# Transformer block with linear attention, routed experts and a shared expert

A Trainium2 kernel in raw Bass, and a series of changes to it. Each change is traced through the code, then its result is given.

The kernel handles NQ = 8 chunks of Q = 4 tiles of 128 tokens, and each engine runs its own list of small functions inside one block. For each chunk, TensorE, ScalarE, VectorE and GpSimd compute normalised attention, a second normalisation and the router logits. TensorE, VectorE and GpSimd then turn counts into row positions, and GpSimd scatters the rows into `x_slots`. NG = 12 groups of expert slots are loaded by SP, multiplied on TensorE, stored to `y_slots` and gathered back, while a shared expert runs on the normalised rows. Semaphores, most of them counted per chunk or per group, order the exchanges between engines, and `link` orders dependent VectorE instructions through `dch`.

## The inputs

The reference program's inputs, by name, type and shape:

~~~text
L0_attn_x: float32 [4, 1024, 128]
L0_attn_Wq: float32 [128, 128]
L0_attn_bq: float32 [128]
L0_attn_Wk: float32 [128, 128]
L0_attn_bk: float32 [128]
L0_attn_Wv: float32 [128, 128]
L0_attn_bv: float32 [128]
L0_attn_Wo: float32 [128, 128]
L0_attn_bo: float32 [128]
L0_attn_m: float32 [16]
L0_ffn_router_w: float32 [16, 128]
L0_ffn_gate_up_proj: float32 [16, 128, 256]
L0_ffn_down_proj: float32 [16, 128, 128]
L0_ffn_shared_gate_w: float32 [512, 128]
L0_ffn_shared_up_w: float32 [512, 128]
L0_ffn_shared_down_w: float32 [128, 512]
~~~

## The kernel

This version passes the check below. Parts that the changes do not touch are left out, as marked.

~~~python
from contextlib import ExitStack
import numpy as np
import concourse.bass as bass
from concourse import mybir
ALU = mybir.AluOpType
ACT = mybir.ActivationFunctionType
AX = mybir.AxisListType
F32 = mybir.dt.float32
F32R = mybir.dt.float32r
I32 = mybir.dt.int32
P = 128
def build_block(nc, S, x, x_t, w_in, b_in, Wo, bo, m_col_in, router_t, gate_up, down, shared_gate, shared_up,
                shared_down, out):
    _, NT, D = x.shape
    HEADS = 16
    HD = D // HEADS
    _, E, F2 = gate_up.shape
    F = F2 // 2
    SF = shared_gate.shape[1]
    T = NT * P
    Q = 4
    NQ = NT // Q
    QB = S // P // Q
    KC = SF // P
    NG = -(-(NT + E - 1) // Q)
    SLOTS = NG * Q
    QKV = 3 * D
    W = D + 1
    QRING = 2
    RING = 3
    EPS = 1e-5
    YRING = 4
    REG = T + P
    KEY0 = P - 1
    FAR = float(2 ** 18)
    FLOOR = 1e-24
    TINY = 1e-30
    APART = 1e-12
    assert D == P and F == P and QB == 2 and NG == 12 and KC == 4 and NQ == 8 and E * REG < FAR
    x_slots = nc.dram_tensor("x_slots", (E * REG, W), F32, kind="Internal").ap()
    y_slots = nc.dram_tensor("y_slots", (SLOTS * P, D), F32, kind="Internal").ap()
    with ExitStack() as ctx:
        def sb(name, shape, dt=F32):
            return ctx.enter_context(nc.sbuf_tensor(name, shape, dt))
        def sem(name):
            return ctx.enter_context(nc.semaphore(name))
# ... lines 47 to 52 left out
        rs1 = sb("rs1", [P, NT])
        nm2 = sb("nm2", [P, NT])
        st2 = sb("st2", [P, NT, 6])
        mv2 = sb("mv2", [P, NT, 2])
        rs2 = sb("rs2", [P, NT])
        w_o = sb("w_o", [P, D])
        ident = sb("ident", [P, P])
        before = sb("before", [P, P])
        ones = sb("ones", [P, P])
        eps_col = sb("eps_col", [P, 1])
        zero_col = sb("zero_col", [P, 1])
        slot_col = sb("slot_col", [P, 1])
        slot_row = sb("slot_row", [P, 1])
        floor_col = sb("floor_col", [P, 1])
        floor_neg = sb("floor_neg", [P, 1])
        rwT = sb("rwT", [P, E])
        sgT = sb("sgT", [P, 2, SF], F32R)
        suT = sb("suT", [P, 2, SF], F32R)
        sdT = sb("sdT", [P, KC * D])
        w_gu = sb("w_gu", [P, E, F2])
        w_dn = sb("w_dn", [P, E, D])
        sg_act = sb("sg_act", [P, 2, 512])
        s_act = sb("s_act", [P, 2, 512])
        far = sb("far", [P, Q, E])
        place_of = sb("place_of", [P, Q, E])
        near = sb("near", [P, Q])
        hot = sb("hot", [P, NQ, E, Q])
        from_slot = sb("from_slot", [P, NQ, Q])
        y_row = sb("y_row", [P, NT], I32)
        incl = sb("incl", [P, 2, E, Q])
        offs = sb("offs", [P, E, Q])
        rank = sb("rank", [P, Q])
        run_mask = sb("run_mask", [P, E, Q])
        seen = sb("seen", [P, NQ + 1, E])
        pos = sb("pos", [P, NT], I32)
        first_row = sb("first_row", [P, E])
        e_no = sb("e_no", [P, E])
        tot_i = sb("tot_i", [P, E], I32)
        til_i = sb("til_i", [P, E], I32)
        til = sb("til", [P, E])
        til_end = sb("til_end", [P, E])
        row_a = sb("row_a", [P, E])
        last_row = sb("last_row", [P, E])
        here_e = sb("here_e", [P, E])
        past = sb("past", [P, E])
        slot_e = sb("slot_e", [P, 1])
        slot_a = sb("slot_a", [P, 1])
        used = sb("used", [P, 1])
        slot_cols = sb("slot_cols", [P, 2])
        table = sb("table", [1, 2, SLOTS], I32)
        with ExitStack() as attention:
            def sb_a(name, shape, dt=F32):
                return attention.enter_context(nc.sbuf_tensor(name, shape, dt))
# ... lines 106 to 137 left out
        bank = [ctx.enter_context(nc.psum_tensor(f"bank{i}", [P, 512], F32)) for i in range(4)]
        pair = ctx.enter_context(nc.psum_tensor("quad_banks", [P, 4, 512], F32))
        ps_hT, ps_qy, ps_vk, ps_log = bank
        ps_gT, ps_aT, ps_yg = bank[3], bank[1], bank[2]
        Y_BANK = [bank[n] for n in (1, 0, 0, 1, 0, 1, 0, 1)]
# ... lines 143 to 159 left out
        qT_mm, qT_sb, y_mm, x1_rdy = sem("qT_mm"), sem("qT_sb"), sem("y_mm"), sem("x1_rdy")
        var2, std2, rstd2, h_rdy = sem("var2"), sem("std2"), sem("rstd2"), sem("h_rdy")
        w_hi, w_lo, log_mm = sem("w_hi"), sem("w_lo"), sem("log_mm")
        hT_hi_rdy, hT_rdy = sem("hT_hi_rdy"), sem("hT_rdy")
        cnt_rdy, seen_rdy, base_mm, pos_rdy = sem("cnt_rdy"), sem("seen_rdy"), sem("base_mm"), sem("pos_rdy")
        tot_mm, cols_rdy, cols_mm, table_rdy = sem("tot_mm"), sem("cols_rdy"), sem("cols_mm"), sem("table_rdy")
        scat = [sem("scat0"), sem("scat1")]
        s_gu_mm, s_silu, s_act_rdy, s_dn_mm = sem("s_gu_mm"), sem("s_silu"), sem("s_act_rdy"), sem("s_dn_mm")
        y_free = sem("y_free")
        xg_ld = [sem(f"xg_ld{g}") for g in range(NG)]
        logit_rdy, logit_act, esc_rdy = sem("logit_rdy"), sem("logit_act"), sem("esc_rdy")
        gT_mm, gT_sb, e_gu_mm, e_silu, e_act_rdy = (
            sem("gT_mm"), sem("gT_sb"), sem("e_gu_mm"), sem("e_silu"), sem("e_act_rdy"))
        aT_mm, aT_sb, e_dn_mm, yg_rdy = sem("aT_mm"), sem("aT_sb"), sem("e_dn_mm"), sem("yg_rdy")
        y_st = [sem(f"y_st{i}") for i in range(YRING)]
        y_row_rdy = sem("y_row_rdy")
        back = [sem("back0"), sem("back1")]
        fin, out_st = sem("fin"), sem("out_st")
        block = ctx.enter_context(nc.Block())
        def tiles(c):
            return range(Q * c, Q * c + Q)
        table_cols = table[:].rearrange("o a n -> o (a n)")
        def gate_up_banks(par):
            return pair[:, 2 * par:2 * par + 2, :].rearrange("p a (b n) -> p (a b) n", b=2)
        def log_bank(c):
            return ps_vk if c in (5, 7) else ps_log
        def slot_values(which, g, engine, top):
            _, vals = nc.values_load_multi_w_load_instructions(
                table_cols[0:1, which * SLOTS + g * Q:which * SLOTS + g * Q + Q], engines=(engine,), min_val=0,
                max_val=top, skip_runtime_bounds_check_because="VectorE made them of counts and ranks in range")
            return vals
        @block.sync
        def _(sp):
            for c in range(NQ):
                sp.dma_start(xT[:, 512 * c:512 * c + 512], x_t[:, 512 * c:512 * c + 512]).then_inc(ld_xt[c], 16)
                sp.dma_start(xres[:, Q * c:Q * c + Q, :], x[:, Q * c:Q * c + Q, :]).then_inc(ld_x[c], 16)
                if c == 0:
                    sp.dma_start(b_qkv[:], b_in.partition_broadcast(P)).then_inc(ld_b, 16)
            sp.dma_start(w_sh[:, 0], shared_gate).then_inc(ld_sg, 16)
            sp.dma_start(w_sh[:, 1], shared_up).then_inc(ld_su, 16)
            sp.wait_ge(z_done, 1)
            heads_of = x_slots.rearrange("(e r) d -> r e d", e=E)
            sp.dma_start(heads_of[0:P], zeros[:]).then_inc(zero_st, 16)
            sp.dma_start(sdT[:], shared_down).then_inc(ld_sd, 16)
            sp.dma_start(w_gu[:], gate_up).then_inc(ld_wg, 16)
            sp.dma_start(w_dn[:], down).then_inc(ld_wd, 16)
            def load(g):
                first = slot_values(0, g, mybir.EngineType.SP, E * REG - P)
                if g == 0:
                    sp.wait_ge(zero_st, 16)
                    for landed in scat:
                        sp.wait_ge(landed, 16 * NT // 2)
                for j in range(Q):
                    sp.dma_start(xg[:, g * Q + j, :], x_slots[bass.ds(first[j], P), :]).then_inc(xg_ld[g], 16)
            def store(g):
                sp.wait_ge(yg_rdy, g + 1)
                sp.dma_start(y_slots[g * Q * P:(g + 1) * Q * P, :].rearrange("(j p) d -> p j d", p=P), yg[:, g % YRING]
                             ).then_inc(y_st[g % YRING], 16)
            sp.wait_ge(table_rdy, 1)
            for g in range(NG):
                load(g)
            for g in range(NG):
                store(g)
            for c in range(0, NQ, 2):
                sp.wait_ge(fin, c + 1)
                sp.dma_start(out[:, Q * c:Q * c + Q, :], xres[:, Q * c:Q * c + Q, :]).then_inc(out_st, 16)
            sp.wait_ge(out_st, 16 * NQ)
        @block.gpsimd
        def _(pool):
            g = nc.gpsimd
            g.memset(zero_col[:], 0.0).then_inc(k_col, 1)
            g.memset(eps_col[:], EPS)
            g.memset(floor_col[:], FLOOR)
            g.memset(floor_neg[:], -FLOOR)
            g.memset(ident[:], 0.0)
            g.memset(before[:], 1.0)
            g.memset(ones[:], 1.0)
            g.memset(head_mask[:], 1.0)
            g.memset(two_col[:], 1.0)
            g.memset(run_mask[:], 1.0)
            g.memset(seen[:, 0], 0.0).then_inc(k_pool, 1)
            pool.wait_ge(k_pool, 1)
            g.affine_select(out=ident[:], in_=ident[:], compare_op=ALU.not_equal, fill=1.0, base=0,
                            pattern=[[-1, P]], channel_multiplier=1).then_inc(k_id, 1)
            g.affine_select(out=head_mask[:], in_=head_mask[:], compare_op=ALU.is_ge, fill=0.0, base=0,
                            pattern=[[-HD, HEADS], [0, HD]], channel_multiplier=1).then_inc(k_pool, 1)
            g.affine_select(out=before[:], in_=before[:], compare_op=ALU.is_gt, fill=0.0, base=0,
                            pattern=[[1, P]], channel_multiplier=-1)
            g.affine_select(out=two_col[:], in_=two_col[:], compare_op=ALU.is_gt, fill=0.0, base=0,
                            pattern=[[0, 1]], channel_multiplier=1)
            g.affine_select(out=run_mask[:], in_=run_mask[:], compare_op=ALU.not_equal, fill=0.0, base=0,
                            pattern=[[0, E], [1, Q]], channel_multiplier=0)
            pool.wait_ge(k_pool, 2)
            g.affine_select(out=head_mask[:], in_=head_mask[:], compare_op=ALU.is_ge, fill=0.0, base=HD - 1,
                            pattern=[[HD, HEADS], [0, HD]], channel_multiplier=-1).then_inc(k_pool, 1)
            g.iota(place_of[:], pattern=[[0, Q], [REG, E]], base=KEY0, channel_multiplier=0,
                   allow_small_or_imprecise_dtypes=True)
            g.iota(first_row[:], pattern=[[REG, E]], base=P, channel_multiplier=0,
                   allow_small_or_imprecise_dtypes=True)
            g.iota(e_no[:], pattern=[[1, E]], base=0, channel_multiplier=0, allow_small_or_imprecise_dtypes=True)
            g.iota(slot_col[:], pattern=[[0, 1]], base=0, channel_multiplier=1,
                   allow_small_or_imprecise_dtypes=True)
            g.iota(slot_row[:], pattern=[[0, 1]], base=0, channel_multiplier=P,
                   allow_small_or_imprecise_dtypes=True).then_inc(k_ids, 1)
            def scale_heads(c, col, r_col, done):
                pool.wait_ge(rn_rdy, c + 1)
                v = qkv[:, c % QRING, :, col:col + D].rearrange("p j (n d) -> p j n d", d=HD)
                r = rn[:, c % 2, :, r_col:r_col + HEADS].unsqueeze(3).broadcast_to([P, Q, HEADS, HD])
                g.tensor_tensor(v, v, r, ALU.mult).then_inc(done, 1)
            def scale_v(c):
                scale_heads(c, 2 * D, HEADS, v_rdy)
            def scale_q(c):
                scale_heads(c, 0, 0, q_rdy)
            def hT_lo(c):
                pool.wait_ge(hT_hi_rdy, c + 1)
                g.tensor_tensor(hT[:, 1, 512 * c:512 * c + 512], hT_full[:, 512 * c:512 * c + 512],
                                hT[:, 0, 512 * c:512 * c + 512].bitcast(F32), ALU.subtract).then_inc(hT_rdy, 1)
            def count(c):
                pool.wait_ge(cnt_rdy, c + 1)
                if c >= 1:
                    pool.wait_ge(seen_rdy, c)
                g.tensor_tensor(seen[:, c + 1], seen[:, c], incl[:, c % 2, :, Q - 1], ALU.add).then_inc(seen_rdy, 1)
            def scatter(t):
                if t % Q == 0:
                    pool.wait_ge(pos_rdy, t // Q + 1)
                if t >= 2:
                    pool.wait_ge(scat[t % 2], 16 * (t // 2))
                g.indirect_dma_start(out=x_slots, out_offset=bass.IndirectOffsetOnAxis(ap=pos[:, t:t + 1], axis=0),
                                     in_=h_rows[:, t, :], in_offset=None).then_inc(scat[t % 2], 16)
            scale_v(0)
            scale_q(0)
            scale_v(1)
            scale_q(1)
            scale_v(2)
            scale_q(2)
            scale_v(3)
            scale_q(3)
            hT_lo(0)
            count(0)
            scatter(0)
            scatter(1)
            hT_lo(1)
            scatter(2)
            scatter(3)
            scale_v(4)
            scale_q(4)
            count(1)
            scale_v(5)
            scale_q(5)
            scatter(4)
            scatter(5)
            scatter(6)
            count(2)
            scatter(7)
            hT_lo(2)
            scatter(8)
            scatter(9)
            hT_lo(3)
            scatter(10)
            scatter(11)
            count(3)
            scale_v(6)
            scale_q(6)
            scatter(12)
            scatter(13)
            scale_v(7)
            scatter(14)
            scatter(15)
            scale_q(7)
            scatter(16)
            scatter(17)
            count(4)
            hT_lo(4)
            scatter(18)
            scatter(19)
            count(5)
            hT_lo(5)
            scatter(20)
            scatter(21)
            hT_lo(6)
            scatter(22)
            scatter(23)
            count(6)
            hT_lo(7)
            scatter(24)
            scatter(25)
            scatter(26)
            scatter(27)
            count(7)
            scatter(28)
            scatter(29)
            scatter(30)
            scatter(31)
            for stored in y_st:
                pool.wait_ge(stored, 16 * NG // YRING)
            pool.wait_ge(y_row_rdy, 1)
            for t in range(NT):
                if t >= 2:
                    pool.wait_ge(back[t % 2], 16 * (t // 2))
                g.indirect_dma_start(out=h_rows[:, t, 0:D], out_offset=None, in_=y_slots,
                                     in_offset=bass.IndirectOffsetOnAxis(ap=y_row[:, t:t + 1], axis=0)
                                     ).then_inc(back[t % 2], 16)
        @block.scalar
        def _(act):
# ... lines 364 to 378 left out
            def std(dst, mv, var, done, c):
                t = slice(Q * c, Q * c + Q)
                act.wait_ge(var, c + 1)
                a.activation(dst[:, t], mv[:, t, 1], ACT.Sqrt, bias=eps_col[:], scale=1.0).then_inc(done, 1)
            def std_x(c):
                std(rs1, mv1, var1, std1, c)
            def std_h(c):
                std(rs2, mv2, var2, std2, c)
            def x1_copy(c):
                act.wait_ge(y_mm, c + 1)
                a.copy(xres[:, Q * c:Q * c + Q, :], ps_qy[:].rearrange("p (j d) -> p j d", d=D)).then_inc(x1_rdy, 1)
            def norm_h(c):
                act.wait_ge(rstd2, c + 1)
                act.wait_ge(x1_rdy, c + 1)
                for t in tiles(c):
                    last = a.activation(h_rows[:, t, 0:D], xres[:, t, :], ACT.Identity, bias=nm2[:, t:t + 1],
                                        scale=rs2[:, t:t + 1])
                last.then_inc(h_rdy, 1)
            def hT_copy(c):
                act.wait_ge(hT_mm, c + 1)
                a.copy(hT_full[:, 512 * c:512 * c + 512], ps_hT[:]).then_inc(hT_sb, 1)
            def hT_hi(c):
                act.wait_ge(hT_sb, c + 1)
                a.copy(hT[:, 0, 512 * c:512 * c + 512], hT_full[:, 512 * c:512 * c + 512]).then_inc(hT_hi_rdy, 1)
            def square(c):
                act.wait_ge(qkv_sb, 2 * (c + 1))
                if c >= 1:
                    act.wait_ge(ssum, c)
                a.activation(sq[:], qkv[:, c % QRING, :, 0:2 * D], ACT.Square).then_inc(sq_done, 1)
            def head_norms(c):
                act.wait_ge(ssum, c + 1)
                a.activation(ss[:, c % 2], ss[:, c % 2], ACT.Relu, bias=floor_neg[:], scale=1.0).then_inc(floored, 1)
                if c >= 2:
                    act.wait_ge(q_rdy, c - 1)
                act.wait_ge(floored, c + 1)
                a.activation(rn[:, c % 2], ss[:, c % 2], ACT.Sqrt, bias=floor_col[:], scale=1.0).then_inc(nrm, 1)
            def qT_copy(c):
                act.wait_ge(qT_mm, c + 1)
                if c >= RING:
                    act.wait_ge(y_mm, c - RING + 1)
                a.copy(qT[:, c % RING], ps_qy[:]).then_inc(qT_sb, 1)
            def wb_copy(b):
                act.wait_ge(wb_mm, b + 1)
                if b >= 2:
                    act.wait_ge(y_mm, QB * (b - 1))
                a.copy(wb[:, b % 2], ps_vk[:, D:2 * D]).then_inc(wb_rdy, 1)
            def weights_hi(n):
                act.wait_ge((ld_sg, ld_su)[n], 16)
                a.copy((sgT, suT)[n][:, 0], w_sh[:, n]).then_inc(w_hi, 1)
            def silu_shared(n):
                act.wait_ge(s_gu_mm, n + 1)
                a.activation(sg_act[:, n % 2], pair[:, 2 * (n % 2)], ACT.Silu).then_inc(s_silu, 1)
            def score_silu(g):
                act.wait_ge(logit_rdy, g + 1)
                here = slice(g * Q, g * Q + Q)
                a.activation(logit_silu[:, here], logit[:, here], ACT.Silu).then_inc(logit_act, 1)
            def rows_copy(g):
                act.wait_ge(gT_mm, g + 1)
                if g >= 2:
                    act.wait_ge(e_gu_mm, g - 1)
                a.copy(xgT[:, g % 2], ps_gT[:]).then_inc(gT_sb, 1)
            def gate(g):
                act.wait_ge(e_gu_mm, g + 1)
                if g >= 2:
                    act.wait_ge(e_act_rdy, g - 1)
                act.wait_ge(esc_rdy, g + 1)
                for j in range(Q):
                    last = a.activation(eg_act[:, g % 2, j], gate_up_banks(g % 2)[:, j, 0:F], ACT.Silu,
                                        scale=esc[:, g * Q + j:g * Q + j + 1])
                last.then_inc(e_silu, 1)
            def take_y(g):
                act.wait_ge(e_dn_mm, g + 1)
                if g >= YRING:
                    act.wait_ge(y_st[g % YRING], 16 * (g // YRING))
                a.copy(yg[:, g % YRING], ps_yg[:].rearrange("p (j d) -> p j d", d=D)).then_inc(yg_rdy, 1)
# ... lines 454 to 615 left out
        def _(dve):
            v = nc.vector
            links = [0]
            def link(ins):
                links[0] += 1
                ins.then_inc(dch, 1)
                dve.wait_ge(dch, links[0])
            def stats(c, st, mv, done):
                for t in tiles(c):
                    last = v.bn_stats(st[:, t, :], xres[:, t, :])
                link(last)
                for t in tiles(c):
                    last = v.bn_aggr(mv[:, t, :], st[:, t, :])
                last.then_inc(done, 1)
            def x_stats(c):
                dve.wait_ge(ld_x[c], 16)
                stats(c, st1, mv1, var1)
            def x_scales(c):
                t = slice(Q * c, Q * c + Q)
                dve.wait_ge(std1, c + 1)
                v.reciprocal(rs1[:, t], rs1[:, t]).then_inc(rstd1, 1)
            def x1_stats(c):
                dve.wait_ge(x1_rdy, c + 1)
                stats(c, st2, mv2, var2)
            def h_scales(c):
                t = slice(Q * c, Q * c + Q)
                dve.wait_ge(std2, c + 1)
                link(v.reciprocal(rs2[:, t], rs2[:, t]))
                v.scalar_tensor_tensor(out=nm2[:, t], in0=mv2[:, t, 0], scalar=-1.0, in1=rs2[:, t], op0=ALU.mult,
                                       op1=ALU.mult).then_inc(rstd2, 1)
            def take(c, h):
                if c == 0 and h == 0:
                    dve.wait_ge(ld_b, 16)
                if h == 0:
                    dve.wait_ge(rstd1, c + 1)
                    if c >= QRING:
                        dve.wait_ge(qT_mm, c - QRING + 1)
                        dve.wait_ge(vk_mm, c - QRING + 1)
                dve.wait_ge(qkv_mm, 2 * c + h + 1)
                for j in (2 * h, 2 * h + 1):
                    t = Q * c + j
                    last = v.scalar_tensor_tensor(out=qkv[:, c % QRING, j, :], in0=pair[:, j, 0:QKV],
                                                  scalar=rs1[:, t:t + 1], in1=b_qkv[:], op0=ALU.mult, op1=ALU.add)
                last.then_inc(qkv_sb, 1)
            def head_sums(c):
                dve.wait_ge(sq_done, c + 1)
                if c >= 2:
                    dve.wait_ge(nrm, c - 1)
                v.tensor_reduce(ss[:, c % 2], sq[:].rearrange("p j (n d) -> p j n d", d=HD), AX.X, ALU.add
                                ).then_inc(ssum, 1)
            def inv_norms(c):
                dve.wait_ge(nrm, c + 1)
                v.reciprocal(rn[:, c % 2], rn[:, c % 2]).then_inc(rn_rdy, 1)
            def mask_vk(b):
                if b == 0:
                    dve.wait_ge(mask_rdy, 1)
                dve.wait_ge(vk_mm, QB * (b + 1))
                if b >= 2:
                    dve.wait_ge(wb_mm, b - 1)
                v.tensor_tensor(vkm[:, b % 2], ps_vk[:, 0:D], head_mask[:], ALU.mult).then_inc(vkm_rdy, 1)
            def weights_lo(n):
                dve.wait_ge(w_hi, n + 1)
                w = (sgT, suT)[n]
                v.tensor_tensor(w[:, 1], w_sh[:, n], w[:, 0].bitcast(F32), ALU.subtract).then_inc(w_lo, 1)
            def choose(c):
                dve.wait_ge(log_mm, c + 1)
                logits = log_bank(c)[:, 0:Q * E].rearrange("p (t e) -> p t e", e=E)
                top = h_rows[:, Q * c:Q * c + Q, D]
                link(v.tensor_reduce(top, logits, AX.X, ALU.max))
                link(v.tensor_tensor(far[:], logits, top.unsqueeze(2).broadcast_to([P, Q, E]), ALU.is_lt))
                link(v.scalar_tensor_tensor(out=far[:], in0=far[:], scalar=FAR, in1=place_of[:], op0=ALU.mult,
                                            op1=ALU.add))
                link(v.tensor_reduce(near[:], far[:], AX.X, ALU.min))
                link(v.tensor_tensor(hot[:, c].rearrange("p e t -> p t e"), far[:],
                                     near[:].unsqueeze(2).broadcast_to([P, Q, E]), ALU.is_equal))
                if c >= 2:
                    dve.wait_ge(seen_rdy, c - 1)
                v.tensor_tensor_scan(incl[:, c % 2].rearrange("p e t -> p (e t)"),
                                     run_mask[:].rearrange("p e t -> p (e t)"),
                                     hot[:, c].rearrange("p e t -> p (e t)"), 0.0, ALU.mult, ALU.add).then_inc(cnt_rdy, 1)
            def place(c):
                dve.wait_ge(base_mm, c + 1)
                base = log_bank(c)[:, 128:128 + E]
                link(v.tensor_tensor(offs[:], incl[:, c % 2], base.unsqueeze(2).broadcast_to([P, E, Q]), ALU.add))
                link(v.tensor_tensor(offs[:], offs[:], hot[:, c], ALU.mult))
                link(v.tensor_reduce(rank[:], offs[:].rearrange("p e t -> p t e"), AX.X, ALU.add))
                v.tensor_tensor(pos[:, Q * c:Q * c + Q], rank[:], near[:], ALU.add).then_inc(pos_rdy, 1)
            def slot_rows():
                dve.wait_ge(tot_mm, 1)
                totals = ps_vk[:, 160:160 + E]
                link(v.tensor_scalar(tot_i[:], totals, float(P - 1), None, ALU.add))
                link(v.tensor_scalar(til_i[:], tot_i[:], P.bit_length() - 1, None, ALU.logical_shift_right))
                link(v.tensor_copy(til[:], til_i[:]))
                link(v.tensor_tensor_scan(til_end[:], ones[:, 0:E], til[:], 0.0, ALU.mult, ALU.add))
                link(v.scalar_tensor_tensor(out=last_row[:], in0=totals, scalar=0.0, in1=first_row[:], op0=ALU.add,
                                            op1=ALU.add))
                link(v.scalar_tensor_tensor(out=row_a[:], in0=til_end[:], scalar=float(-P), in1=last_row[:],
                                            op0=ALU.mult, op1=ALU.add))
                v.tensor_scalar(used[:], slot_col[:], til_end[:, E - 1:E], None, ALU.is_lt)
                link(v.tensor_scalar(past[:], til_end[:], slot_col[:], None, ALU.is_le))
                link(v.tensor_reduce(slot_e[:], past[:], AX.X, ALU.add))
                link(v.tensor_scalar(here_e[:], e_no[:], slot_e[:], None, ALU.is_equal))
                link(v.tensor_tensor(here_e[:], here_e[:], row_a[:], ALU.mult))
                link(v.tensor_reduce(slot_a[:], here_e[:], AX.X, ALU.add))
                v.tensor_scalar(slot_cols[:, 1:2], slot_e[:], float(E - 1), float(D), ALU.min, ALU.mult)
                v.scalar_tensor_tensor(out=slot_cols[:, 0:1], in0=slot_a[:], scalar=slot_row[:], in1=used[:],
                                       op0=ALU.add, op1=ALU.mult).then_inc(cols_rdy, 1)
            def take_table():
                dve.wait_ge(cols_mm, 1)
                v.tensor_copy(table[:].rearrange("o a n -> o (a n)"), ps_vk[0:1, 256:256 + 2 * SLOTS]
                              ).then_inc(table_rdy, 1)
            def y_rows():
                link(v.tensor_tensor(offs_all[:], hot[:], row_a[:].unsqueeze(1).unsqueeze(3).broadcast_to([P, NQ, E, Q]),
                                     ALU.mult))
                link(v.tensor_reduce(from_slot[:], offs_all[:].rearrange("p c e t -> p c t e"), AX.X, ALU.add))
                v.tensor_tensor(y_row[:], pos[:], from_slot[:].rearrange("p c t -> p (c t)"), ALU.subtract
                                ).then_inc(y_row_rdy, 1)
            def act_shared(n):
                dve.wait_ge(s_silu, n + 1)
                if n >= 2:
                    dve.wait_ge(s_dn_mm, n - 1)
                v.tensor_tensor(s_act[:, n % 2], pair[:, 2 * (n % 2) + 1], sg_act[:, n % 2], ALU.mult
                                ).then_inc(s_act_rdy, 1)
            def add_shared(c):
                dve.wait_ge(s_dn_mm, (c + 1) * KC)
                r = xres[:, Q * c:Q * c + Q, :]
                v.tensor_tensor(r, Y_BANK[c][:].rearrange("p (j d) -> p j d", d=D), r, ALU.add).then_inc(y_free, 1)
            def add_experts(c):
                for landed in back:
                    dve.wait_ge(landed, 16 * (Q // 2) * (c + 1))
                dve.wait_ge(y_free, c + 1)
                r = xres[:, Q * c:Q * c + Q, :]
                v.tensor_tensor(r, r, h_rows[:, Q * c:Q * c + Q, 0:D], ALU.add).then_inc(fin, 1)
            def score_logit(g):
                dve.wait_ge(xg_ld[g], 16 * Q)
                here = slice(g * Q, g * Q + Q)
                link(v.tensor_tensor(logit_inv[:, here], xg[:, here, D], xg[:, here, D], ALU.mult))
                link(v.tensor_scalar(logit_inv[:, here], logit_inv[:, here], TINY, APART, ALU.is_lt, ALU.mult))
                v.tensor_tensor(logit[:, here], logit_inv[:, here], xg[:, here, D], ALU.add).then_inc(logit_rdy, 1)
                dve.wait_ge(logit_rdy, g + 1)
                link(v.reciprocal(logit_inv[:, here], logit[:, here]))
            def score(g):
                dve.wait_ge(logit_act, g + 1)
                here = slice(g * Q, g * Q + Q)
                v.tensor_tensor(esc[:, here], logit_silu[:, here], logit_inv[:, here], ALU.mult).then_inc(esc_rdy, 1)
            def gated(g):
                dve.wait_ge(e_silu, g + 1)
                dve.wait_ge(esc_rdy, g + 1)
                if g >= 2:
                    dve.wait_ge(aT_mm, g - 1)
                for j in range(Q):
                    last = v.scalar_tensor_tensor(out=e_act[:, g % 2, j], in0=gate_up_banks(g % 2)[:, j, F:F2],
                                                  scalar=esc[:, g * Q + j:g * Q + j + 1], in1=eg_act[:, g % 2, j],
                                                  op0=ALU.mult, op1=ALU.mult)
                last.then_inc(e_act_rdy, 1)
            def turned_act(g):
                dve.wait_ge(aT_mm, g + 1)
                if g >= 2:
                    dve.wait_ge(e_dn_mm, g - 1)
                v.tensor_copy(e_actT[:, g % 2], ps_aT[:]).then_inc(aT_sb, 1)
            def scale_mask():
                dve.wait_ge(ach, 2)
                dve.wait_ge(k_pool, 3)
                v.tensor_scalar(head_mask[:], head_mask[:], m_tmp[:, 3:4], None, ALU.mult).then_inc(mask_rdy, 1)
            def bias_rows():
                dve.wait_ge(ld_bo, 16)
                dve.wait_ge(k_ids, 1)
                v.tensor_copy(ones_r[:], ones[0:2, :])
                link(v.tensor_copy(bo_top[:], bo_in[:]))
                link(v.tensor_scalar(bo_top[:].bitcast(F32), bo_top[:].bitcast(F32), two_col[:], None, ALU.mult))
                v.tensor_tensor(bo_two[:], bo_in[:].unsqueeze(1).broadcast_to([2, Q, D]),
                                bo_top[:].bitcast(F32).unsqueeze(1).broadcast_to([2, Q, D]), ALU.subtract
                                ).then_inc(bo_rdy, 1)
# ... lines 789 to 980 left out
        def _(pe):
            te = nc.tensor
            def center_weights():
                pe.wait_ge(ld_wa, 16)
                te.matmul(pair[:, 0, 0:QKV], w_qkv[:, 0:D], w_qkv[:, D:D + QKV], start=True, stop=True
                          ).then_inc(wc_mm, 1)
            def free(after):
                if after:
                    pe.wait_ge(*after)
            def project(c, h, after=None):
                if c == 0 and h == 0:
                    pe.wait_ge(wc_rdy, 1)
                if h == 0:
                    pe.wait_ge(ld_xt[c], 16)
                free(after)
                for j in (2 * h, 2 * h + 1):
                    last = te.matmul(pair[:, j, 0:QKV], xT[:, P * (Q * c + j):P * (Q * c + j + 1)], w_c[:], start=True,
                                     stop=True)
                last.then_inc(qkv_mm, 1)
            def v_by_k(c, after=None):
                h = c % QB
                pe.wait_ge(v_rdy, c + 1)
                free(after)
                for j in range(Q):
                    last = te.matmul(ps_vk[:, 0:D], qkv[:, c % QRING, j, 2 * D:QKV], qkv[:, c % QRING, j, D:2 * D],
                                     start=(h == 0 and j == 0), stop=(h == QB - 1 and j == Q - 1))
                last.then_inc(vk_mm, 1)
            def fold_wo(b):
                if b == 0:
                    pe.wait_ge(ld_wo, 16)
                pe.wait_ge(vkm_rdy, b + 1)
                te.matmul(ps_vk[:, D:2 * D], vkm[:, b % 2], w_o[:], start=True, stop=True).then_inc(wb_mm, 1)
            def turn_q(c, after=None):
                if c == 0:
                    pe.wait_ge(k_id, 1)
                pe.wait_ge(q_rdy, c + 1)
                free(after)
                for j in range(Q):
                    last = te.transpose(ps_qy[:, P * j:P * j + P], qkv[:, c % QRING, j, 0:D], ident[:])
                last.then_inc(qT_mm, 1)
            def attend(c, after=None):
                if c == 0:
# ... lines 1023 to 1029 left out
                for j in range(Q):
                    last = te.matmul(ps_qy[:, P * j:P * j + P], qT[:, c % RING, P * j:P * j + P], wb[:, c // QB % 2],
                                     start=False, stop=(j == Q - 1))
                last.then_inc(y_mm, 1)
            def turn_h(c, after=None):
                pe.wait_ge(h_rdy, c + 1)
                free(after)
                for j, t in enumerate(tiles(c)):
                    last = te.transpose(ps_hT[:, P * j:P * j + P], h_rows[:, t, 0:D], ident[:])
                last.then_inc(hT_mm, 1)
            def route(c, after=None):
                if c == 0:
                    pe.wait_ge(ld_rw, 16)
                pe.wait_ge(hT_sb, c + 1)
                free(after)
                for j in range(Q):
                    last = te.matmul(log_bank(c)[:, E * j:E * j + E], hT_full[:, P * (Q * c + j):P * (Q * c + j + 1)],
                                     rwT[:], start=True, stop=True)
                last.then_inc(log_mm, 1)
            def count_before(c):
                pe.wait_ge(cnt_rdy, c + 1)
                to = log_bank(c)[:, 128:128 + E]
                mine = incl[:, c % 2, :, Q - 1]
                if c == 0:
                    te.matmul(to, before[:], mine, start=True, stop=True).then_inc(base_mm, 1)
                else:
                    te.matmul(to, before[:], mine, start=True, stop=False)
                    pe.wait_ge(seen_rdy, c)
                    te.matmul(to, ones[:], seen[:, c], start=False, stop=True).then_inc(base_mm, 1)
            def count_all(after):
                pe.wait_ge(seen_rdy, NQ)
                free(after)
                te.matmul(ps_vk[:, 160:160 + E], ones[:], seen[:, NQ], start=True, stop=True).then_inc(tot_mm, 1)
            def turn_table():
                pe.wait_ge(cols_rdy, 1)
                te.matmul(ps_vk[0:1, 256:256 + SLOTS], slot_cols[:, 0:1], ident[:, 0:SLOTS], start=True, stop=True)
                te.matmul(ps_vk[0:1, 256 + SLOTS:256 + 2 * SLOTS], slot_cols[:, 1:2], ident[:, 0:SLOTS], start=True,
                          stop=True).then_inc(cols_mm, 1)
            def split_product(to, lhs, rhs):
                te.matmul(to, lhs[:, 0], rhs[:, 0], start=True, stop=False)
                te.matmul(to, lhs[:, 0], rhs[:, 1], start=False, stop=False)
                return te.matmul(to, lhs[:, 1], rhs[:, 0], start=False, stop=True)
            def gate_up_shared(n, after=None):
                c, k = divmod(n, KC)
                if n == 0:
                    pe.wait_ge(w_lo, 2)
                pe.wait_ge(hT_rdy, c + 1)
                free(after)
                h = hT[:, :, 512 * c:512 * c + 512]
                split_product(pair[:, 2 * (k % 2)], sgT[:, :, P * k:P * k + P], h)
                split_product(pair[:, 2 * (k % 2) + 1], suT[:, :, P * k:P * k + P], h).then_inc(s_gu_mm, 1)
            def down_shared(n, after=None):
                c, k = divmod(n, KC)
                if n == 0:
                    pe.wait_ge(ld_sd, 16)
                pe.wait_ge(s_act_rdy, n + 1)
                free(after)
                for j in range(Q):
                    here = slice(P * j, P * j + P)
                    last = te.matmul(Y_BANK[c][:, here], s_act[:, n % 2, here], sdT[:, D * k:D * k + D],
                                     start=(k == 0 and j == 0), stop=(k == KC - 1 and j == Q - 1))
                last.then_inc(s_dn_mm, 1)
            gu_cols = w_gu[:].rearrange("p e c -> p (e c)")
            dn_cols = w_dn[:].rearrange("p e c -> p (e c)")
            held = {}
            def turn_rows(g, after=None):
                pe.wait_ge(xg_ld[g], 16 * Q)
                free(after)
                for j in range(Q):
                    mm = te.transpose(ps_gT[:, P * j:P * j + P], xg[:, g * Q + j, 0:D], ident[:])
                mm.then_inc(gT_mm, 1)
            def gate_up_experts(g, after=None):
                if g == 0:
                    pe.wait_ge(table_rdy, 1)
                    pe.wait_ge(ld_wg, 16)
                held[g] = slot_values(1, g, mybir.EngineType.PE, (E - 1) * D)
                pe.wait_ge(gT_sb, g + 1)
                free(after)
                for j in range(Q):
                    mm = te.matmul(gate_up_banks(g % 2)[:, j, :], xgT[:, g % 2, P * j:P * j + P],
                                   gu_cols[:, bass.ds(held[g][j] * 2, F2)], start=True, stop=True)
                mm.then_inc(e_gu_mm, 1)
            def turn_act(g, after=None):
                pe.wait_ge(e_act_rdy, g + 1)
                free(after)
                for j in range(Q):
                    mm = te.transpose(ps_aT[:, P * j:P * j + P], e_act[:, g % 2, j, :], ident[:])
                mm.then_inc(aT_mm, 1)
            def down_experts(g, after=None):
                if g == 0:
                    pe.wait_ge(ld_wd, 16)
                pe.wait_ge(aT_sb, g + 1)
                free(after)
                cols = held.pop(g)
                for j in range(Q):
                    here = slice(P * j, P * j + P)
                    mm = te.matmul(ps_yg[:, here], e_actT[:, g % 2, here], dn_cols[:, bass.ds(cols[j], D)], start=True,
                                   stop=True)
                mm.then_inc(e_dn_mm, 1)
# ... lines 1129 to 1311 left out
_INS = ["L0_attn_x", "x_t", "w_in", "b_in", "L0_attn_Wo", "L0_attn_bo", "m_of_column", "router_t", "gate_up", "down",
        "shared_gate", "shared_up", "shared_down"]
def _laid_out(inputs):
    a = {name: np.asarray(value) for name, value in inputs.items()}
    B, S, D = a["L0_attn_x"].shape
# ... lines 1317 to 1332 left out
def kernel(**inputs):
    import concourse.bacc as bacc
    from concourse.bass_utils import run_bass_kernel_spmd
    nc = bacc.Bacc("TRN2", target_bir_lowering=False, num_devices=1)
    B, S, D = inputs["L0_attn_x"].shape
    arrays = _laid_out(inputs)
    args = [nc.dram_tensor(name, a.shape, F32, kind="ExternalInput").ap() for name, a in arrays.items()]
    out = nc.dram_tensor("out", arrays["L0_attn_x"].shape, F32, kind="ExternalOutput").ap()
    build_block(nc, S, *args, out)
    laid = run_bass_kernel_spmd(nc, [arrays], core_ids=[0]).results[0]["out"]
    return np.ascontiguousarray(np.asarray(laid).transpose(1, 0, 2)).reshape(B, S, D)
~~~

## The check

Each version is built for the chip and then run in the instruction-level simulator with its race detector on. The run must end, and the outputs must be finite and agree with the reference within bounds. A version can fail by a data race (a PSUM bank conflict among them), a semaphore race, a deadlock, NaN or inf, wrong values, a read of memory that it has not written, or a refusal by the build. The simulator fills memory that was never written with NaN and refuses most reads of bytes that still belong to an earlier tile.

## Change 1, to the kernel above

~~~diff
--- before.py
+++ after.py
@@ -641,8 +641,9 @@
                 t = slice(Q * c, Q * c + Q)
                 dve.wait_ge(std2, c + 1)
                 link(v.reciprocal(rs2[:, t], rs2[:, t]))
-                v.scalar_tensor_tensor(out=nm2[:, t], in0=mv2[:, t, 0], scalar=-1.0, in1=rs2[:, t], op0=ALU.mult,
-                                       op1=ALU.mult).then_inc(rstd2, 1)
+                for n in tiles(c):
+                    last = v.tensor_scalar(nm2[:, n:n + 1], mv2[:, n, 0:1], rs2[:, n:n + 1], -1.0, ALU.mult, ALU.mult)
+                last.then_inc(rstd2, 1)
             def take(c, h):
                 if c == 0 and h == 0:
                     dve.wait_ge(ld_b, 16)
~~~

In h_scales the single scalar_tensor_tensor that fills nm2 for a chunk becomes four tensor_scalar instructions, one per tile, each taking its rs2 column as a pointer scalar. Two things are to be checked: whether the reciprocal into rs2 has completed before any of the four reads its scalar, and whether the one rstd2 increment on the last instruction covers all four nm2 columns that norm_h reads.

`std_h(c)` writes rs2 on ScalarE, and h_scales passes `dve.wait_ge(std2, c + 1)` before `link(v.reciprocal(rs2[:, t], rs2[:, t]))`. Inside `link`, the reciprocal raises `dch` by 1 and `dve.wait_ge(dch, links[0])` follows with that count. All four tensor_scalar instructions stand behind this wait. The Trainium skill's page "VectorE: DVE Perf Modes" says a [P, 1] statistic that the very next instruction reads as its scalar, with no semaphore between the two, is read stale. Here the wait stands, and the reciprocal covers all four columns, so each scalar is final.

For chunk c the four instructions write nm2 columns 4c to 4c+3, one each, and `last` is the one on column 4c+3. VectorE's queue is strict FIFO into one eight-stage pipeline, so the first three columns leave the pipe before the fourth completes. One rstd2 increment per chunk gives c+1 after chunk c, the number in norm_h's `act.wait_ge(rstd2, c + 1)`. Multiplying by -1.0 second only moves a sign flip, and chunks share no column. Both places hold.

Verdict: it passes the check.

Result: the version passed the check.

## Change 2, to the kernel above

This one passes the check and is taken as given; a later change starts from it.

~~~diff
--- before.py
+++ after.py
@@ -80,8 +80,6 @@
         from_slot = sb("from_slot", [P, NQ, Q])
         y_row = sb("y_row", [P, NT], I32)
         incl = sb("incl", [P, 2, E, Q])
-        offs = sb("offs", [P, E, Q])
-        rank = sb("rank", [P, Q])
         run_mask = sb("run_mask", [P, E, Q])
         seen = sb("seen", [P, NQ + 1, E])
         pos = sb("pos", [P, NT], I32)
@@ -183,6 +181,12 @@
             return pair[:, 2 * par:2 * par + 2, :].rearrange("p a (b n) -> p (a b) n", b=2)
         def log_bank(c):
             return ps_vk if c in (5, 7) else ps_log
+        def far_of(c):
+            return log_bank(c)[:, 192:192 + Q * E].rearrange("p (t e) -> p t e", e=E)
+        def offs_of(c):
+            return log_bank(c)[:, 256:256 + Q * E].rearrange("p (e t) -> p e t", t=Q)
+        def rank_of(c):
+            return log_bank(c)[:, 320:320 + Q]
         def slot_values(which, g, engine, top):
             _, vals = nc.values_load_multi_w_load_instructions(
                 table_cols[0:1, which * SLOTS + g * Q:which * SLOTS + g * Q + Q], engines=(engine,), min_val=0,
@@ -696,10 +700,11 @@
             def place(c):
                 dve.wait_ge(base_mm, c + 1)
                 base = log_bank(c)[:, 128:128 + E]
-                link(v.tensor_tensor(offs[:], incl[:, c % 2], base.unsqueeze(2).broadcast_to([P, E, Q]), ALU.add))
-                link(v.tensor_tensor(offs[:], offs[:], hot[:, c], ALU.mult))
-                link(v.tensor_reduce(rank[:], offs[:].rearrange("p e t -> p t e"), AX.X, ALU.add))
-                v.tensor_tensor(pos[:, Q * c:Q * c + Q], rank[:], near[:], ALU.add).then_inc(pos_rdy, 1)
+                offs, rank = offs_of(c), rank_of(c)
+                link(v.tensor_tensor(offs, incl[:, c % 2], base.unsqueeze(2).broadcast_to([P, E, Q]), ALU.add))
+                link(v.tensor_tensor(offs, offs, hot[:, c], ALU.mult))
+                link(v.tensor_reduce(rank, offs.rearrange("p e t -> p t e"), AX.X, ALU.add))
+                v.tensor_tensor(pos[:, Q * c:Q * c + Q], rank, near[:], ALU.add).then_inc(pos_rdy, 1)
             def slot_rows():
                 dve.wait_ge(tot_mm, 1)
                 totals = ps_vk[:, 160:160 + E]
~~~

## Change 3, to the kernel above

~~~diff
--- before.py
+++ after.py
@@ -216,10 +216,30 @@
                 sp.dma_start(y_slots[g * Q * P:(g + 1) * Q * P, :].rearrange("(j p) d -> p j d", p=P), yg[:, g % YRING]
                              ).then_inc(y_st[g % YRING], 16)
             sp.wait_ge(table_rdy, 1)
-            for g in range(NG):
-                load(g)
-            for g in range(NG):
-                store(g)
+            load(0)
+            load(1)
+            load(2)
+            load(3)
+            load(4)
+            load(5)
+            load(6)
+            load(7)
+            load(8)
+            store(0)
+            store(1)
+            load(9)
+            store(2)
+            load(10)
+            load(11)
+            store(3)
+            store(4)
+            store(5)
+            store(6)
+            store(7)
+            store(8)
+            store(9)
+            store(10)
+            store(11)
             for c in range(0, NQ, 2):
                 sp.wait_ge(fin, c + 1)
                 sp.dma_start(out[:, Q * c:Q * c + Q, :], xres[:, Q * c:Q * c + Q, :]).then_inc(out_st, 16)
@@ -290,57 +310,53 @@
             scale_q(0)
             scale_v(1)
             scale_q(1)
+            scale_q(2)
             scale_v(2)
-            scale_q(2)
+            count(0)
             scale_v(3)
             scale_q(3)
-            hT_lo(0)
-            count(0)
             scatter(0)
             scatter(1)
-            hT_lo(1)
+            count(1)
             scatter(2)
             scatter(3)
+            hT_lo(0)
             scale_v(4)
             scale_q(4)
-            count(1)
+            scatter(4)
             scale_v(5)
+            scatter(5)
             scale_q(5)
-            scatter(4)
-            scatter(5)
             scatter(6)
+            scatter(7)
+            hT_lo(1)
             count(2)
-            scatter(7)
             hT_lo(2)
+            scale_v(6)
+            scale_q(6)
             scatter(8)
             scatter(9)
-            hT_lo(3)
             scatter(10)
             scatter(11)
-            count(3)
-            scale_v(6)
-            scale_q(6)
+            scale_v(7)
             scatter(12)
             scatter(13)
-            scale_v(7)
+            count(3)
             scatter(14)
+            count(4)
             scatter(15)
             scale_q(7)
             scatter(16)
             scatter(17)
-            count(4)
-            hT_lo(4)
             scatter(18)
             scatter(19)
-            count(5)
-            hT_lo(5)
+            hT_lo(3)
             scatter(20)
             scatter(21)
-            hT_lo(6)
+            count(5)
             scatter(22)
             scatter(23)
             count(6)
-            hT_lo(7)
             scatter(24)
             scatter(25)
             scatter(26)
~~~

The SP loops over load and store become one interleaved list, and the GpSimd list of scale, count, hT_lo and scatter calls is replaced by another. Two things are to be checked: whether the GpSimd calls raise hT_rdy to every count that gate_up_shared waits for, and whether no store's yg_rdy wait depends on a load placed behind it on SP.

hT_rdy is raised by `hT_lo`, 1 per call, on GpSimd. The new list holds `hT_lo(0)`, `hT_lo(1)`, `hT_lo(2)` and `hT_lo(3)`. The lines for chunks 4 to 7 are deleted, and the unchanged tail has only scatters, `count(7)`, the y_st and y_row_rdy waits and the gathers with their back waits. The semaphore can therefore reach 4 and no more.

`gate_up_shared(n)` takes `c, k = divmod(n, KC)` with KC = 4, so n = 0 to 15 ask for counts 1 to 4, and n = 16 has c = 4. Its `pe.wait_ge(hT_rdy, c + 1)` asks for 5 and never passes. s_gu_mm stays at 16, so `silu_shared(16)` waits for 17 and `act_shared(16)` waits for s_silu 17. `add_shared(4)` needs s_dn_mm 20, y_free cannot pass 4, and SP never sees fin 5.

On SP, `load(g)` precedes `store(g)` for every g: `store(2)` stands behind `load(9)`, `store(3)` behind `load(11)`. The missing hT_rdy counts alone leave the engines deadlocked.

Verdict: it deadlocks.

Result: the version deadlocked.

~~~text
DeadlockException: Deadlock detected!
simulate(): machine quiescent with 17 timeline(s) still parked — deadlock:
  core 0 I-1261: parked on SemWait { wait: SyncWait { sync_type: semaphore, id: 181, ant_name: Some("s_gu_mm"), wait_mode: sem_ge_imm, wait_value: Some(17), wait_reg: None }, receive_overhead_ns: 8 }
  core 0 I-1263: parked on DeviceAcquire { device: Engine { engine: Activation, component: WAIT_STAGE }, role: OTHER, parts: DeviceParts { mask: 65535, mode: 0 } }
  core 0 I-1265: parked on DeviceAcquire { device: Engine { engine: Activation, component: WAIT_STAGE }, role: OTHER, parts: DeviceParts { mask: 65535, mode: 0 } }
  core 0 I-1267: parked on DeviceAcquire { device: Engine { engine: Activation, component: WAIT_STAGE }, role: OTHER, parts: DeviceParts { mask: 65535, mode: 0 } }
[cut]
~~~

## Change 4, on top of change 2

This one passes the check and is taken as given; later changes start from it.

~~~diff
--- before.py
+++ after.py
@@ -645,8 +645,9 @@
                 t = slice(Q * c, Q * c + Q)
                 dve.wait_ge(std2, c + 1)
                 link(v.reciprocal(rs2[:, t], rs2[:, t]))
-                v.scalar_tensor_tensor(out=nm2[:, t], in0=mv2[:, t, 0], scalar=-1.0, in1=rs2[:, t], op0=ALU.mult,
-                                       op1=ALU.mult).then_inc(rstd2, 1)
+                for n in tiles(c):
+                    last = v.tensor_scalar(nm2[:, n:n + 1], mv2[:, n, 0:1], rs2[:, n:n + 1], -1.0, ALU.mult, ALU.mult)
+                last.then_inc(rstd2, 1)
             def take(c, h):
                 if c == 0 and h == 0:
                     dve.wait_ge(ld_b, 16)
@@ -685,12 +686,13 @@
                 dve.wait_ge(log_mm, c + 1)
                 logits = log_bank(c)[:, 0:Q * E].rearrange("p (t e) -> p t e", e=E)
                 top = h_rows[:, Q * c:Q * c + Q, D]
+                far = far_of(c)
                 link(v.tensor_reduce(top, logits, AX.X, ALU.max))
-                link(v.tensor_tensor(far[:], logits, top.unsqueeze(2).broadcast_to([P, Q, E]), ALU.is_lt))
-                link(v.scalar_tensor_tensor(out=far[:], in0=far[:], scalar=FAR, in1=place_of[:], op0=ALU.mult,
+                link(v.tensor_tensor(far, logits, top.unsqueeze(2).broadcast_to([P, Q, E]), ALU.is_lt))
+                link(v.scalar_tensor_tensor(out=far, in0=far, scalar=FAR, in1=place_of[:], op0=ALU.mult,
                                             op1=ALU.add))
-                link(v.tensor_reduce(near[:], far[:], AX.X, ALU.min))
-                link(v.tensor_tensor(hot[:, c].rearrange("p e t -> p t e"), far[:],
+                link(v.tensor_reduce(near[:], far, AX.X, ALU.min))
+                link(v.tensor_tensor(hot[:, c].rearrange("p e t -> p t e"), far,
                                      near[:].unsqueeze(2).broadcast_to([P, Q, E]), ALU.is_equal))
                 if c >= 2:
                     dve.wait_ge(seen_rdy, c - 1)
~~~

## Change 5, on top of change 4

~~~diff
--- before.py
+++ after.py
@@ -73,13 +73,14 @@
         w_dn = sb("w_dn", [P, E, D])
         sg_act = sb("sg_act", [P, 2, 512])
         s_act = sb("s_act", [P, 2, 512])
-        far = sb("far", [P, Q, E])
         place_of = sb("place_of", [P, Q, E])
         near = sb("near", [P, Q])
         hot = sb("hot", [P, NQ, E, Q])
         from_slot = sb("from_slot", [P, NQ, Q])
         y_row = sb("y_row", [P, NT], I32)
         incl = sb("incl", [P, 2, E, Q])
+        offs = sb("offs", [P, E, Q])
+        rank = sb("rank", [P, Q])
         run_mask = sb("run_mask", [P, E, Q])
         seen = sb("seen", [P, NQ + 1, E])
         pos = sb("pos", [P, NT], I32)
@@ -645,9 +646,8 @@
                 t = slice(Q * c, Q * c + Q)
                 dve.wait_ge(std2, c + 1)
                 link(v.reciprocal(rs2[:, t], rs2[:, t]))
-                for n in tiles(c):
-                    last = v.tensor_scalar(nm2[:, n:n + 1], mv2[:, n, 0:1], rs2[:, n:n + 1], -1.0, ALU.mult, ALU.mult)
-                last.then_inc(rstd2, 1)
+                v.scalar_tensor_tensor(out=nm2[:, t], in0=mv2[:, t, 0], scalar=-1.0, in1=rs2[:, t], op0=ALU.mult,
+                                       op1=ALU.mult).then_inc(rstd2, 1)
             def take(c, h):
                 if c == 0 and h == 0:
                     dve.wait_ge(ld_b, 16)
~~~

The SBUF buffer far is removed, SBUF buffers offs and rank are declared again, and h_scales returns to one scalar_tensor_tensor for nm2. Two things are to be checked: whether choose and place bind far, offs and rank to their log_bank(c) views before each use, and whether the nm2 instruction reads rs2 after its reciprocal completes and raises rstd2 once per chunk.

choose executes `far = far_of(c)` above its is_lt instruction, and place executes `offs, rank = offs_of(c), rank_of(c)` above its first `link`. An assignment makes the names local to the function, so the outer SBUF offs and rank are hidden in place and stay untouched; their unwritten bytes are never read. Removing far gives back 16E bytes per partition, while offs and rank add 16E + 16. Buffers between them move by 16E and those after by 32, so 4-byte alignment stands. The first kernel held all three buffers, so the space suffices.

`std_h(c)` waits for var2, which follows bn_aggr into mv2, then writes rs2 and raises std2. h_scales waits for std2, and `link` puts a `dch` wait between the reciprocal and the next instruction. The scalar_tensor_tensor thus reads finished mv2 and rs2, both starting at partition 0. It writes all four nm2 columns in one instruction and raises rstd2 by 1, so norm_h's wait for c + 1 covers the chunk. Both places hold.

Verdict: it passes the check.

Result: the version passed the check.
